# A change to a kernel

A Trainium2 kernel in raw Bass. Each change is traced through the code before it is run; then its result is given, and at the end why.

## The inputs

From the reference program:

~~~python
kernel_name = 'mk_xattn_seq_d4_seqx_r4_45b73f'
~~~

The reference program's inputs, by name, type and shape:

~~~text
x: float32 [8, 512, 256]
ctx_1024: float32 [8, 512, 256]
mask_BxSxS2_bk0: bool [8, 512, 512]
mask_SxS_bk1: bool [512, 512]
L0_xattn_qn_w: float32 [256]
L0_xattn_qn_b: float32 [256]
L0_xattn_cn_w: float32 [256]
L0_xattn_cn_b: float32 [256]
L0_xattn_n2_w: float32 [256]
L0_xattn_n2_b: float32 [256]
L0_xattn_q_w: float32 [256, 256]
L0_xattn_kv_w: float32 [256, 512]
L0_xattn_proj_w: float32 [256, 256]
L0_xattn_proj_b: float32 [256]
L0_xattn_fc1_w: float32 [256, 1024]
L0_xattn_fc1_b: float32 [1024]
L0_xattn_fc2_w: float32 [1024, 256]
L0_xattn_fc2_b: float32 [256]
L1_xattn_ca_qw: float32 [256, 256]
L1_xattn_ca_qb: float32 [256]
L1_xattn_ca_kw: float32 [256, 256]
L1_xattn_ca_kb: float32 [256]
L1_xattn_ca_vw: float32 [256, 256]
L1_xattn_ca_vb: float32 [256]
L1_xattn_ca_ow: float32 [256, 256]
L1_xattn_ca_ob: float32 [256]
L1_xattn_sa_qw: float32 [256, 256]
L1_xattn_sa_qb: float32 [256]
L1_xattn_sa_kw: float32 [256, 256]
L1_xattn_sa_kb: float32 [256]
L1_xattn_sa_vw: float32 [256, 256]
L1_xattn_sa_vb: float32 [256]
L1_xattn_sa_ow: float32 [256, 256]
L1_xattn_sa_ob: float32 [256]
L1_xattn_w1: float32 [256, 1024]
L1_xattn_b1: float32 [1024]
L1_xattn_w2: float32 [1024, 256]
L1_xattn_b2: float32 [256]
L1_xattn_ln1_g: float32 [256]
L1_xattn_ln1_b: float32 [256]
L1_xattn_ln2_g: float32 [256]
L1_xattn_ln2_b: float32 [256]
L1_xattn_ln3_g: float32 [256]
L1_xattn_ln3_b: float32 [256]
L2_xattn_ln1_g: float32 [256]
L2_xattn_ln1_b: float32 [256]
L2_xattn_w_qkv: float32 [768, 256]
L2_xattn_w_prj1: float32 [256, 256]
L2_xattn_b_prj1: float32 [256]
L2_xattn_ln2_g: float32 [256]
L2_xattn_ln2_b: float32 [256]
L2_xattn_w_q: float32 [256, 256]
L2_xattn_w_kv: float32 [512, 256]
L2_xattn_w_prj2: float32 [256, 256]
L2_xattn_b_prj2: float32 [256]
L2_xattn_ln3_g: float32 [256]
L2_xattn_ln3_b: float32 [256]
L2_xattn_w_fc1: float32 [1024, 256]
L2_xattn_b_fc1: float32 [1024]
L2_xattn_w_fc2: float32 [256, 1024]
L2_xattn_b_fc2: float32 [256]
L3_xattn_wq: float32 [256, 1024]
L3_xattn_wk: float32 [256, 1024]
L3_xattn_wv: float32 [256, 1024]
L3_xattn_wo: float32 [1024, 256]
L3_xattn_norm_w: float32 [256]
~~~

## The kernel

This version passes the check below. Parts that the changes do not touch are left out, as marked.

~~~python
from contextlib import ExitStack
import numpy as np
import concourse.bass as bass
from concourse import mybir
P = 128
B = 8
S = 512
D = 256
C = D // P
T = S // P
H = 16
DH = D // H
DL = 64
HL = H * DL
FF = 4 * D
FC = FF // P
G = H // 4
STEPS = G * T
SLOTS = 2 * STEPS
GB = P // DH
NP = H // 2
ROWS = 6 * DH
KROWS = ROWS + 3
BIG = 2.0 ** 100
LEAD = 6
LN_EPS, RMS_EPS = 1e-5, 1e-6
# ... lines 27 to 29 left out
ALU = mybir.AluOpType
ACT = mybir.ActivationFunctionType
AX = mybir.AxisListType.X
STAGES = range(6)
OWN_KEYS = (2, 3)
MASKED = (0, 2)
CAUSAL = 3
BIASED = (1, 2)
MLP = (0, 2, 4)
Q_SLOTS = (0, 0, 0, 1, 1, 2)
K_SLOTS = (0, 1, 2, 0, 1, 0)
CUR_USES = {"m1": 5, "s0": 10, "r0": 12, "m2": 13, "s1": 18, "r1": 20, "m3": 21, "s2": 26, "r2": 28}
PREV_USES = {"s3": 2, "r3": 4, "y0": 7, "y1": 7}
MLP_USES = {"h0": 15, "h1": 15, "fa0": 17, "fa1": 17, "fa2": 19, "fa3": 19, "za": 22,
            "fb0": 23, "fb1": 23, "fb2": 25, "fb3": 25, "zb": 27}
NXT_USES = {"x0": 6, "x1": 6, "q0": 8, "q1": 10, "k0": 11, "k1": 12, "v0": 14, "v1": 14, "m0": 29}
CTX_USES = {"c0": 9, "c1": 9}
COUNT_USES = {"w": 16}
class Unit:
    def __init__(self, s, b, parity):
        self.s, self.b, self.parity = s, b, parity
class Body:
    def __init__(self, prev, cur, nxt, count_masks=False):
        self.prev, self.cur, self.nxt = prev, cur, nxt
# ... lines 54 to 66 left out
        self.uses = sorted(found, key=lambda f: f[0])
        self.order = {(who, u): i for i, (_, who, u) in enumerate(self.uses)}
    def at(self, slot):
        return [(who, u) for k, who, u in self.uses if k == slot]
def last_uses():
    uses = ["x0", "x1"] + [f"v{i}" for i in range(2 * T)] + ["q0", "k0", "m0a", "m0b"]
    for m in range(NP):
        more = m + 1 < NP
        uses += [f"q{m + 1}"] * more + [f"s{m - 1}"] * (m > 0) + [f"k{m + 1}", f"m{m + 1}a", f"m{m + 1}b"] * more
    return uses + [f"s{NP - 1}", "y0", "y1"]
LAST = last_uses()
class Place:
    def __init__(self, body, before, step=0, i=0):
        self.body, self.before, self.step, self.i = body, before, step, i
    def bank(self, who, use):
        return (self.before + self.body.order[who, use]) % 2
    def fills(self, who, use):
        return self.i * (self.step // 2) + (self.before + self.body.order[who, use]) // 2
def schedule():
    out = [(0, [(Body(None, None, 0), None, None, 0)])]
    for s in range(5):
        out.append((0, [(Body(s - 1 if s else None, s, s), B - 1, 0, 1)]))
        out.append((B // 2 - 1, [(Body(s, s, s), o - 1, o, o + 1) for o in (1, 2)]))
        out.append((0, [(Body(s, s, s + 1 if s < 4 else None, count_masks=s == 1), B - 2, B - 1, 0)]))
    out.append((0, [(Body(4, None, None), B - 1, None, None)]))
    return out
SCHEDULE = schedule()
FIRST_LAST = sum(len(body.uses) * max(turns, 1) for turns, bodies in SCHEDULE for body, *_ in bodies)
assert len(LAST) % 2 == 0
VECS = {}
# ... lines 97 to 109 left out
NVEC = _at
N_QKV = 3 * C * D + D
N_WO = G * D + 2 * D
def per_unit(s):
# ... lines 114 to 116 left out
    return {
# ... lines 118 to 122 left out
        "q_stacked": 96 * a, "k_stacked": 96 * a,
        "s_full": 4 * STEPS * a or 8 * NP, "s_read": 4 * STEPS * a or 8 * NP,
        "split": 4 * G * a, "rows_in0": 32 * a, "rows_in1": 32 * a,
        "st_full": 4 * STEPS * a or 8 * NP, "exp_done": 4 * STEPS * a or 8 * NP,
# ... lines 127 to 129 left out
PER = [per_unit(s) for s in STAGES]
AHEAD = {"x_out": 16, "summed": 1}
def positive(n):
    return not isinstance(n, int) or n > 0
def build(nc, x, ctx, ctxT, maskB, maskBT, maskS, maskST, vecs, wa, wm1, wm2, w5, eye, pick, tri, triT, out):
    with ExitStack() as stack:
        def sb(name, shape, dt=F32):
            return stack.enter_context(nc.sbuf_tensor(name, shape, dt))
        def ps(name, shape):
            return stack.enter_context(nc.psum_tensor(name, shape, F32))
        def semaphore(name):
            return stack.enter_context(nc.semaphore(name))
        sem = {n: semaphore(n) for n in PER[0]}
        small_full = [semaphore(f"small_full{i}") for i in range(2)]
        small_read = [semaphore(f"small_read{i}") for i in range(2)]
        consts_in = semaphore("consts_in")
        consts_set = semaphore("consts_set")
        qkv_in = semaphore("qkv_in")
        wo_in = semaphore("wo_in")
        wm_in = semaphore("wm_in")
        w5_in = semaphore("w5_in")
        maskS_in = semaphore("maskS_in")
        pensS = semaphore("pensS")
        valid_set = semaphore("valid_set")
        ones_row = semaphore("ones_row")
        def count(name, u, k):
            return u.b * PER[u.s][name] + (AHEAD.get(name, 0) + B * sum(PER[i][name] for i in range(u.s)) + k)
        def walk(eng, run):
            before = 0
            for turns, bodies in SCHEDULE:
                step = sum(len(body.uses) for body, *_ in bodies)
                assert not turns or step % 2 == 0
                def one_turn(i, before):
                    for body, *bs in bodies:
                        units = [None if st is None else Unit(st, 2 * i + o if turns else o, o % 2)
                                 for st, o in zip((body.prev, body.cur, body.nxt), bs)]
                        run(Place(body, before, step if turns else 0, i), *units)
                        before += len(body.uses)
                if turns:
                    with eng.Fori(0, turns) as i:
                        one_turn(i, before)
                else:
                    one_turn(0, before)
                before += step * max(turns, 1)
                yield
            assert before == FIRST_LAST
        def last_bank(use):
            return (FIRST_LAST + LAST.index(use)) % 2
        def last_fills(b, use):
            return b * (len(LAST) // 2) + (FIRST_LAST + LAST.index(use)) // 2
        x_mid = nc.dram_tensor("x_mid", (B, S, D), F32).ap()
# ... lines 181 to 187 left out
        cw = gel_flat[:, 0:T * D].rearrange("p (t d) -> p t d", t=T)
        cn = gel_flat[:, T * D:2 * T * D].rearrange("p (t d) -> p t d", t=T)
        stats = sb("stats", [P, 2, T, 6])
        mom = sb("mom", [P, 2, T, 2])
        var = sb("var", [P, 4, T])
        rstd = sb("rstd", [P, 2, T])
        eps = sb("eps", [P, 2, T])
        mhalf = sb("mhalf", [P, T])
        zero = sb("zero", [P, 16])
        scratch = sb("scratch", [P, 4])
        parts = sb("parts", [P, 2, 3, C * S], BF16)
        rest = sb("rest", [P, 2, C, S])
        Qs = sb("Qs", [P, 2, H, S], BF16)
        Ks = sb("Ks", [P, 2, H, S], BF16)
        V = sb("V", [P, 2, T, H, 32])
        probs = sb("probs", [P, 2, 4, S])
        oT = sb("oT", [P, 2, S])
        recip = sb("recip", [P, 2, 16])
        oN = sb("oN", [P, G, S])
        nmax = sb("nmax", [P, 2, T, 4])
        nrest = sb("nrest", [P, 2, T, 4])
        nparts = sb("nparts", [P, 2, T, 3, 4], BF16)
        nrows = sb("nrows", [12, 2, S], BF16)
        masks = sb("masks", [P, 2, T * S], U8)
        pens = sb("pens_sb", [P, 2, T * S], BF16)
        valid = sb("valid", [P, S])
        vtmp = sb("vtmp", [P, S])
        Wqkv = sb("Wqkv", [P, N_QKV])
        Wo = sb("Wo", [P, N_WO])
        W1 = sb("W1", [P, C, FF])
        W2 = sb("W2", [P, FC, D])
        vec = sb("vec", [P, NVEC])
        v_row = Wqkv[:, 3 * C * D:]
        o_row, z_row = Wo[:, G * D:(G + 1) * D], Wo[:, (G + 1) * D:]
        ident = sb("ident", [P, P])
        identb = sb("identb", [P, P], BF16)
        onesb = sb("onesb", [P, P], BF16)
        pickf = sb("pickf", [P, 4])
        onesf = sb("onesf", [P, DL])
        trib = sb("trib", [P, 2, P], BF16)
        trif = probs[:, 0, 0, 0:2 * P].rearrange("p (a n) -> p a n", a=2)
        Wq5, Wk5 = W1, W2[:].rearrange("p a b -> p (a b)").rearrange("p (c n) -> p c n", c=C)
        Wv5 = pens[:].rearrange("p a b -> p (a b)").bitcast(F32).rearrange("p (c n) -> p c n", c=C)
        Wo5 = gel_flat.rearrange("p (m n) -> p m n", m=NP)
        V5 = Qs[:, 0].rearrange("p a b -> p (a b)").bitcast(F32).rearrange("p (t n) -> p t n", t=T)
        o5 = Ks[:, 0].rearrange("p a b -> p (a b)").bitcast(F32).rearrange("p (m n) -> p m n", m=NP)
        pacc = Ks[:, 1].rearrange("p a b -> p (a b)").bitcast(F32)[:, 0:4 * S].rearrange("p (a j n) -> p a j n", a=2, j=2)
        Q5 = oN[0:DL + 1].rearrange("p (a j) n -> p a j n", a=2)
        K5 = rest[0:DL + 1]
        parts_flat = parts[:].rearrange("p a b c -> p (a b c)")
        qb5 = parts_flat[0:DL, 0:4 * S].rearrange("p (a j n) -> p a j n", a=2, j=2)
        kb5 = Qs[0:DL, 1, 0:4, :].rearrange("p (a j) n -> p a j n", a=2)
        wq, wk, wv = (Wqkv[:, i * C * D:(i + 1) * C * D].rearrange("p (c n) -> p c n", c=C) for i in range(3))
        wo = Wo[:, 0:G * D].rearrange("p (g n) -> p g n", g=G)
        def v_(name, i=0):
            return vec[:, VCOL[name] + i:VCOL[name] + i + 1]
        def spread(cols, n):
            return bass.AP(tensor=cols.tensor, offset=cols.offset, ap=[list(cols.ap[0]), [0, n]])
        psS = [ps(f"psS{i}", [P, S]) for i in range(2)]
        psT = [ps(f"psT{i}", [P, S]) for i in range(3)]
        psO = ps("psO", [P, S])
        small = [ps(f"small{i}", [P, S]) for i in range(2)]
        block = stack.enter_context(nc.Block())
        @block.sync
        def _(sp):
            def tokens(a):
                return a.rearrange("(t p) d -> p t d", p=P)
            def at_row(a, u):
                a = a[u.b]
                return a if isinstance(u.b, int) else bass.AP(tensor=a.tensor, offset=sp.snap(a.offset), ap=a.ap)
            def rows_to_stack(place, who, u, g):
                use = f"m{g}"
                sp.wait_ge(small_read[place.bank(who, use)], place.fills(who, use) + 2)
                sp.dma_start(Qs[ROWS:KROWS, u.parity, 4 * g:4 * g + 4, :], nrows[:, g % 2, :])\
                    .then_inc(sem[f"rows_in{g % 2}"], 16)
            def parts_to_stack(u, i, part):
                dst, slots, done = ((Qs, Q_SLOTS, "q_stacked"), (Ks, K_SLOTS, "k_stacked"))[i]
                ready = ("high", "mid", "low")[part]
                sp.wait_ge(sem[ready], count(ready, u, 2 * i + 2))
                for k, p in enumerate(slots):
                    if p == part:
                        sp.dma_start(dst[DH * k:DH * (k + 1), u.parity, :, :], parts[:, i, part, :]).then_inc(sem[done], 16)
            def store(place, u):
                use = "zb" if u.s in MLP else "y1"
                dst = tokens(at_row(x_mid, u))
                sp.wait_ge(small_read[place.bank("prev", use)], place.fills("prev", use) + 2)
                sp.dma_start(dst, xe[:]).then_inc(sem["x_out"], 16)
            def body(place, prev, cur, nxt):
                if nxt is not None:
                    src = tokens(at_row(x if nxt.s == 0 else x_mid, nxt))
                    if positive(n := count("normed", nxt, 0)):
                        sp.wait_ge(sem["normed"], n)
                    sp.dma_start(xw[:], src).then_inc(sem["x_in"], 16)
                    if nxt.s == 0:
                        src = tokens(at_row(ctx, nxt))
                        if positive(n := count("pens", nxt, 0)):
                            sp.wait_ge(sem["pens"], n)
                        sp.dma_start(cw, src).then_inc(sem["ctx_in"], 16)
                        for i, m in enumerate((maskB, maskBT)):
                            sp.dma_start(masks[:, i, :].rearrange("p (t n) -> p t n", t=T),
                                         at_row(m, nxt).rearrange("(t p) n -> p t n", p=P)).then_inc(sem["mask_in"], 16)
                    elif nxt.s not in OWN_KEYS:
                        sp.dma_start(cT[:], at_row(ctxT, nxt).rearrange("(c p) n -> p c n", p=P)).then_inc(sem["ctx_in"], 16)
                if prev is not None:
                    src = tokens(at_row(x if prev.s == 0 else x_mid, prev))
                    if positive(n := count("x_out", prev, 0)):
                        sp.wait_ge(sem["x_out"], n)
                    sp.dma_start(xe[:], src).then_inc(sem["xe_in"], 16)
                if cur is not None:
                    rows_to_stack(place, "cur", cur, 1)
                if prev is not None and prev.s not in MLP:
                    store(place, prev)
                if nxt is not None:
                    for part in range(3):
                        parts_to_stack(nxt, 0, part)
                    parts_to_stack(nxt, 1, 0)
                if cur is not None:
                    rows_to_stack(place, "cur", cur, 2)
                if nxt is not None:
                    for part in (1, 2):
                        parts_to_stack(nxt, 1, part)
                if cur is not None:
                    rows_to_stack(place, "cur", cur, 3)
                if prev is not None and prev.s in MLP:
                    store(place, prev)
                if nxt is not None:
                    rows_to_stack(place, "nxt", nxt, 0)
            for dst, src in ((vec[:], vecs), (ident[:], eye), (pickf[:], pick),
                             (trif[:, 0], tri), (trif[:, 1], triT)):
                sp.dma_start(dst, src).then_inc(consts_in, 16)
            sp.dma_start(Wqkv[:], wa[0, :, 0:N_QKV]).then_inc(qkv_in, 16)
            sp.dma_start(Wo[:], wa[0, :, N_QKV:]).then_inc(wo_in, 16)
            sp.dma_start(W1[:], wm1[0]).then_inc(wm_in, 16)
            sp.dma_start(W2[:], wm2[0]).then_inc(wm_in, 16)
            for n, _ in enumerate(walk(sp, body)):
                s, kind = divmod(n - 1, 3)
                if n >= 1 and s < 4 and kind == 1:
                    sp.dma_start(Wqkv[:], wa[s + 1, :, 0:N_QKV]).then_inc(qkv_in, 16)
                if n >= 1 and s < 5 and kind == 0:
                    if s:
                        sp.wait_ge(sem["x_out"], AHEAD["x_out"] + 16 * B * s)
                        sp.dma_start(Wo[:], wa[s, :, N_QKV:]).then_inc(wo_in, 16)
                    if s in (1, 3):
                        sp.dma_start(W1[:], wm1[(s + 1) // 2]).then_inc(wm_in, 16)
                        sp.dma_start(W2[:], wm2[(s + 1) // 2]).then_inc(wm_in, 16)
                    if s == 1:
                        for i, m in enumerate((maskS, maskST)):
                            sp.dma_start(masks[:, i, :].rearrange("p (t n) -> p t n", t=T),
                                         m.rearrange("(t p) n -> p t n", p=P)).then_inc(maskS_in, 16)
            sp.wait_ge(sem["x_out"], AHEAD["x_out"] + 16 * B * 5)
            for i, dst in enumerate((Wq5[:], Wk5, Wv5, Wo5)):
                sp.dma_start(dst, w5[i].rearrange("p (c n) -> p c n", c=NP if i == 3 else C)).then_inc(w5_in, 16)
            with sp.Fori(0, B) as b:
                u = Unit(5, b, 0)
                sp.wait_ge(sem["x_out"], count("x_out", u, 0))
                sp.dma_start(xw[:], tokens(x_mid[b])).then_inc(sem["x_in"], 16)
                sp.dma_start(cT[:], ctxT[b].rearrange("(c p) n -> p c n", p=P)).then_inc(sem["ctx_in"], 16)
                sp.wait_ge(small_read[last_bank("y1")], last_fills(b, "y1") + 2)
                sp.dma_start(tokens(out[b]), xw[:]).then_inc(sem["x_out"], 16)
            sp.wait_ge(sem["x_out"], AHEAD["x_out"] + 16 * B * len(STAGES))
        @block.tensor
        def _(pe):
            def transposes(dst, c, src):
                for t in range(T):
                    last = nc.tensor.transpose(dst[:, t * P:(t + 1) * P], src[:, t, c * P:(c + 1) * P], ident[:])
                return last
            def projection(dst, w, cols, src):
                for c in range(C):
                    last = nc.tensor.matmul(dst[:], w[:, c, cols], src[:, c, :], start=c == 0, stop=c == C - 1)
                return last
            def token_major(dst, tiles, src, n, w):
                for i, t in enumerate(tiles):
                    for c in range(n):
                        last = nc.tensor.matmul(dst[:, i * D:(i + 1) * D], src[:, c, t * P:(t + 1) * P], w[:, c, :],
                                                start=c == 0, stop=c == n - 1)
                return last
            def max_scores(u, i, j):
                g, qt = divmod(i, T)
                h, q = 4 * g + j, u.parity
                n = (qt + 1) * P if u.s == CAUSAL else S
                if i == 0 and j == 0:
                    pe.wait_ge(sem["q_stacked"], count("q_stacked", u, 96))
                    pe.wait_ge(sem["k_stacked"], count("k_stacked", u, 96))
                    if u.s == 0:
                        pe.wait_ge(sem["pens"], count("pens", u, 1))
                if positive(k := count("s_read", u, 4 * i + j - 1)):
                    pe.wait_ge(sem["s_read"], k)
                dst = psS[j % 2]
                last = nc.tensor.matmul(dst[:, 0:n], Qs[0:ROWS, q, h, qt * P:(qt + 1) * P], Ks[0:ROWS, q, h, 0:n],
                                        start=True, stop=u.s not in (*MASKED, CAUSAL))
                if u.s in MASKED:
                    last = nc.tensor.matmul(dst[:], identb[:], pens[:, 0, qt * S:(qt + 1) * S], start=False, stop=True)
                if u.s == CAUSAL:
                    last = nc.tensor.matmul(dst[:, n - P:n], identb[:], trib[:, 0, :], start=False, stop=True)
                last.then_inc(sem["s_full"], 1)
            def exp_scores(u, i, j):
                g, kt = divmod(i, T)
                h, q, at = 4 * g + j, u.parity, 4 * i + j
                q0 = kt * P if u.s == CAUSAL else 0
                if kt == 0 and j == 0:
                    pe.wait_ge(sem[f"rows_in{g % 2}"], count(f"rows_in{g % 2}", u, 16 * (g // 2 + 1)))
                if u.s == 0 and at == 0:
                    pe.wait_ge(sem["pens"], count("pens", u, 2))
                if at >= 3 or at == 0:
                    if positive(k := count("exp_done", u, at - 2 if at else 0)):
                        pe.wait_ge(sem["exp_done"], k)
                dst = psT[at % 3]
                last = nc.tensor.matmul(dst[:, q0:S], Ks[0:KROWS, q, h, kt * P:(kt + 1) * P], Qs[0:KROWS, q, h, q0:S],
                                        start=True, stop=u.s not in (*MASKED, CAUSAL))
                if u.s in MASKED:
# ... lines 398 to 401 left out
            def outputs(u, i):
                g, kt = divmod(i, T)
                q0 = kt * P if u.s == CAUSAL else 0
                pe.wait_ge(sem["exp_done"], count("exp_done", u, 4 * i + 4))
                if kt == 0 and positive(k := count("o_out", u, g)):
                    pe.wait_ge(sem["o_out"], k)
                for j in range(4):
                    last = nc.tensor.matmul(psO[32 * j:32 * j + 32, q0:S], V[:, u.parity, kt, 4 * g + j, :],
                                            probs[:, i % 2, j, q0:S], start=kt == 0, stop=kt == T - 1)
                last.then_inc(sem["pv_done"], 1)
            def fill(place, who, use, prev, cur, nxt):
                u = {"prev": prev, "cur": cur, "nxt": nxt}[who]
                bank = place.bank(who, use)
                dst = small[bank]
                kind, part = use[0], use[1:]
# ... lines 417 to 422 left out
                if use == "q0":
                    pe.wait_ge(small_read[place.bank("nxt", "x0")], place.fills("nxt", "x0") + 2)
                    pe.wait_ge(small_read[place.bank("nxt", "x1")], place.fills("nxt", "x1") + 2)
                if use == "k0" and u.s == 0:
                    pe.wait_ge(small_read[place.bank("nxt", "c0")], place.fills("nxt", "c0") + 2)
                    pe.wait_ge(small_read[place.bank("nxt", "c1")], place.fills("nxt", "c1") + 2)
                elif use == "k0" and u.s not in OWN_KEYS:
                    pe.wait_ge(sem["ctx_in"], count("ctx_in", u, 16))
                if kind == "m":
                    pe.wait_ge(sem["split"], count("split", u, 4 * (int(part) + 1)))
                if kind == "s":
                    pe.wait_ge(sem["o_out"], count("o_out", u, int(part) + 1))
                if kind == "r":
                    pe.wait_ge(small_read[place.bank(who, "s" + part)], place.fills(who, "s" + part) + 2)
                if use == "q0":
                    pe.wait_ge(qkv_in, 16 * (u.s + 1))
# ... lines 439 to 444 left out
                if use == "fa0":
                    pe.wait_ge(small_read[place.bank("prev", "h0")], place.fills("prev", "h0") + 2)
                    pe.wait_ge(small_read[place.bank("prev", "h1")], place.fills("prev", "h1") + 2)
                if kind == "z":
                    for f in (f"f{part}2", f"f{part}3"):
                        pe.wait_ge(small_read[place.bank("prev", f)], place.fills("prev", f) + 2)
                pe.wait_ge(small_read[bank], place.fills(who, use) + 1)
                if kind in "xch":
                    last = transposes(dst, int(part), cn if kind == "c" else xn)
                elif kind in "qkv":
                    keys = hT if u.s in OWN_KEYS else cT
                    i = int(part)
                    if kind == "v":
                        last = token_major(dst, (2 * i, 2 * i + 1), keys, C, wv)
                    else:
                        last = projection(dst, wq if kind == "q" else wk, slice(i * P, (i + 1) * P), hT if kind == "q" else keys)
                elif kind == "m":
                    for qt in range(T):
                        last = nc.tensor.matmul(dst[0:12, qt * P:(qt + 1) * P],
                                                nparts[:, int(part) % 2, qt, :, :].rearrange("p a b -> p (a b)"), identb[:],
                                                start=True, stop=True)
                elif kind == "s":
                    for qt in range(T):
                        last = nc.tensor.matmul(dst[:, 4 * qt:4 * qt + 4], oT[:, int(part) % 2, qt * P:(qt + 1) * P], pickf[:],
                                                start=True, stop=True)
                elif kind == "r":
                    for at in range(4 * T):
                        qt, j = divmod(at, 4)
                        last = nc.tensor.matmul(dst[32 * j:32 * j + 32, qt * P:(qt + 1) * P],
                                                spread(recip[:, int(part) % 2, at:at + 1], 32), ident[:],
                                                start=True, stop=True)
                elif kind == "y":
                    i = int(part)
                    last = token_major(dst, (2 * i, 2 * i + 1), oN, G, wo)
                elif kind == "f":
                    half, pair = "ab".index(part[0]), int(part[1])
                    for k in range(2):
                        m = 2 * pair + k
# ... lines 483 to 491 left out
            def body(place, prev, cur, nxt):
                for i in range(STEPS):
                    for half in range(2):
                        for j in (2 * half, 2 * half + 1):
                            if cur is not None and i + LEAD < STEPS:
                                max_scores(cur, i + LEAD, j)
                            if nxt is not None and i + LEAD >= STEPS:
                                max_scores(nxt, i + LEAD - STEPS, j)
                            if cur is not None:
                                exp_scores(cur, i, j)
                        if half == 0 and i == 0 and prev is not None:
                            outputs(prev, STEPS - 1)
                        if half == 0 and i > 0 and cur is not None:
                            outputs(cur, i - 1)
                        for who, use in place.body.at(2 * i + half):
                            fill(place, who, use, prev, cur, nxt)
            pe.wait_ge(consts_in, 16 * 5)
            pe.wait_ge(consts_set, 3)
# ... lines 510 to 516 left out
            def last_unit(u, b):
                def take(use):
                    return small[last_bank(use)]
# ... lines 520 to 533 left out
                def project(m, letter):
                    use = f"{letter}{m}"
                    pe.wait_ge(small_read[last_bank(use)], last_fills(b, use) + 1)
                    projection(take(use), Wq5 if letter == "q" else Wk5, slice(m * P, (m + 1) * P),
                               hT if letter == "q" else cT).then_inc(small_full[last_bank(use)], 1)
                def max_scores5(m, qt):
                    if qt == 0:
                        pe.wait_ge(sem["low5"], count("low5", u, 2 * m + 2))
                    for j in range(2):
                        at = 8 * m + 2 * qt + j
                        pe.wait_ge(sem["s_read"], count("s_read", u, at - 1))
                        nc.tensor.matmul(psS[j][:], qb5[:, m % 2, j, qt * P:(qt + 1) * P], kb5[:, m % 2, j, :],
                                         start=True, stop=True).then_inc(sem["s_full"], 1)
                def max_rows(m):
                    pe.wait_ge(sem["s_read"], count("s_read", u, 8 * m + 8))
                    for j in range(2):
                        use = f"m{m}" + "ab"[j]
                        pe.wait_ge(small_read[last_bank(use)], last_fills(b, use) + 1)
                        for qt in range(T):
                            last = nc.tensor.matmul(take(use)[DL:DL + 1, qt * P:(qt + 1) * P], nmax[:, m % 2, qt, j:j + 1],
                                                    ident[:], start=True, stop=True)
                        last.then_inc(small_full[last_bank(use)], 1)
                def exp_scores5(m, kt):
                    for j in range(2):
                        at = 8 * m + 2 * kt + j
                        if kt == 0:
                            use = f"{'qk'[j]}{m}"
                            pe.wait_ge(small_read[last_bank(use)], last_fills(b, use) + 2)
                            use = f"m{m}" + "ab"[j]
                            pe.wait_ge(small_read[last_bank(use)], last_fills(b, use) + 2)
                        pe.wait_ge(sem["exp_done"], count("exp_done", u, at - 1))
                        nc.tensor.matmul(psT[j][:], K5[:, m % 2, j, kt * P:(kt + 1) * P], Q5[:, m % 2, j, :],
                                         start=True, stop=True).then_inc(sem["st_full"], 1)
                def outputs5(m, kt):
                    pe.wait_ge(sem["exp_done"], count("exp_done", u, 8 * m + 2 * kt + 2))
                    if kt == 0:
                        pe.wait_ge(sem["o_out"], count("o_out", u, m))
                    for j in range(2):
                        h = 2 * m + j
                        last = nc.tensor.matmul(psO[DL * j:DL * (j + 1), :], V5[:, kt, h * DL:(h + 1) * DL],
                                                probs[:, kt % 2, j, :], start=kt == 0, stop=kt == T - 1)
                    last.then_inc(sem["pv_done"], 1)
                def sums(m):
                    use = f"s{m}"
                    pe.wait_ge(sem["summed"], count("summed", u, 3 * m + 3))
                    pe.wait_ge(small_read[last_bank(use)], last_fills(b, use) + 1)
                    for j in range(2):
                        last = nc.tensor.matmul(take(use)[DL * j:DL * (j + 1), :], onesf[:], pacc[:, m % 2, j, :],
                                                start=True, stop=True)
                    last.then_inc(small_full[last_bank(use)], 1)
                pe.wait_ge(small_read[last_bank("x0")], last_fills(b, "x0") + 2)
                pe.wait_ge(small_read[last_bank("x1")], last_fills(b, "x1") + 2)
                project(0, "q")
                project(0, "k")
                for qt in range(T):
                    max_scores5(0, qt)
                max_rows(0)
                for m in range(NP):
                    for kt in range(T):
                        exp_scores5(m, kt)
                        if m + 1 < NP:
                            if kt < 2:
                                project(m + 1, "qk"[kt])
                            else:
                                max_scores5(m + 1, 2 * kt - 4)
                                max_scores5(m + 1, 2 * kt - 3)
                        if kt == 0 and m:
                            sums(m - 1)
                        outputs5(m, kt)
                    if m + 1 < NP:
                        max_rows(m + 1)
                sums(NP - 1)
                pe.wait_ge(sem["o_scaled"], count("o_scaled", u, NP))
                for i in range(2):
                    use = f"y{i}"
                    pe.wait_ge(small_read[last_bank(use)], last_fills(b, use) + 1)
                    token_major(take(use), (2 * i, 2 * i + 1), o5, NP, Wo5).then_inc(small_full[last_bank(use)], 1)
            pe.wait_ge(w5_in, 16 * 4)
            pe.wait_ge(ones_row, 1)
            with pe.Fori(0, B) as b:
                last_unit(Unit(5, b, 0), b)
        @block.scalar
        def _(act):
            def exponentials(u, i, j):
                at = 4 * i + j
                q0 = (i % T) * P if u.s == CAUSAL else 0
                act.wait_ge(sem["st_full"], count("st_full", u, at + 1))
                if j == 0 and positive(k := count("pv_done", u, i - 1)):
                    act.wait_ge(sem["pv_done"], k)
                nc.scalar.activation(probs[:, i % 2, j, q0:S], psT[at % 3][:, q0:S], ACT.Exp, scale=float(DH) ** -0.5)\
                    .then_inc(sem["exp_done"], 1)
            def take_outputs(u, g):
                act.wait_ge(sem["pv_done"], count("pv_done", u, T * (g + 1)))
                if positive(k := count("o_scaled", u, g - 1)):
                    act.wait_ge(sem["o_scaled"], k)
                nc.scalar.activation(oT[:, g % 2, :], psO[:], ACT.Copy).then_inc(sem["o_out"], 1)
            def take(place, who, use, prev, cur, nxt):
                u = {"prev": prev, "cur": cur, "nxt": nxt}[who]
                kind, part = use[0], use[1:]
                if kind not in "xchqkmf":
                    return
                bank = place.bank(who, use)
                src = small[bank]
                act.wait_ge(small_full[bank], place.fills(who, use) + 1)
                if kind in "xch":
                    c = int(part)
                    gain, bias = {"x": (f"g{u.s}", f"b{u.s}"), "c": ("gc", "bc"), "h": (f"gm{u.s}", f"bm{u.s}")}[kind]
                    nc.scalar.activation((cT if kind == "c" else hT)[:, c, :], src[:], ACT.Identity, bias=v_(bias, c),
                                         scale=v_(gain, c)).then_inc(small_read[bank], 1)
                elif kind in "qk":
                    i, c = "qk".index(kind), int(part)
                    bias = v_(f"{kind}b{u.s}", c) if u.s in BIASED else 0.0
                    nc.scalar.activation(parts[:, i, 0, c * S:(c + 1) * S], src[:], ACT.Identity, bias=bias).then_inc(sem["high"], 1)
                elif kind == "m":
                    nc.scalar.activation(nrows[:, int(part) % 2, :], src[0:12, :], ACT.Copy).then_inc(small_read[bank], 1)
                else:
                    for k in range(2):
                        m = 2 * int(part[1]) + k
                        last = nc.scalar.activation(gel[:, m, :], src[:, k * D:(k + 1) * D], ACT.Gelu, bias=v_(f"f{u.s}", m))
                    last.then_inc(small_read[bank], 1)
            def middle(place, use):
                i, c = "qk".index(use[0]), int(use[1])
                act.wait_ge(small_read[place.bank("nxt", use)], place.fills("nxt", use) + 2)
                nc.scalar.activation(parts[:, i, 1, c * S:(c + 1) * S], rest[:, i, c, :], ACT.Copy).then_inc(sem["mid"], 1)
            def penalties(i):
                return nc.scalar.activation(pens[:, i, :], masks[:, i, :], ACT.Copy, scale=-BIG)
            def body(place, prev, cur, nxt):
                for slot in range(SLOTS + 1):
                    i, half = divmod(slot, 2)
                    if cur is not None and i < STEPS:
                        exponentials(cur, i, 2 * half)
                        exponentials(cur, i, 2 * half + 1)
                    if slot == 1 and prev is not None:
                        take_outputs(prev, G - 1)
                    if half == 1 and i % T == 0 and i and cur is not None:
                        take_outputs(cur, i // T - 1)
                    for who, use in place.body.at(slot - 1):
                        take(place, who, use, prev, cur, nxt)
                    for who, use in place.body.at(slot - 3):
                        if use[0] in "qk":
                            middle(place, use)
                    if nxt is not None and nxt.s == 0 and slot == 2 * (STEPS - LEAD) - 1:
                        act.wait_ge(sem["mask_in"], count("mask_in", nxt, 32))
                        if cur is not None:
                            act.wait_ge(sem["s_full"], count("s_full", cur, 4 * STEPS))
                        penalties(0).then_inc(sem["pens"], 1)
                if nxt is not None and nxt.s == 0:
                    penalties(1).then_inc(sem["pens"], 1)
            act.wait_ge(consts_in, 16 * 5)
            nc.scalar.activation(identb[:], ident[:], ACT.Copy)
            nc.scalar.activation(trib[:], trif[:], ACT.Copy).then_inc(consts_set, 1)
            for n, _ in enumerate(walk(act, body)):
                if n == 4:
                    act.wait_ge(maskS_in, 32)
                    penalties(0)
                    penalties(1).then_inc(pensS, 1)
            def last_unit(u, b):
                for c in range(C):
                    use = f"x{c}"
                    act.wait_ge(small_full[last_bank(use)], last_fills(b, use) + 1)
                    nc.scalar.activation(hT[:, c, :], small[last_bank(use)][:], ACT.Copy, scale=v_("g5", c))\
                        .then_inc(small_read[last_bank(use)], 1)
                for i in range(0, 2 * T, 2):
                    use = f"v{i}"
                    act.wait_ge(small_full[last_bank(use)], last_fills(b, use) + 1)
                    nc.scalar.activation(V5[:, i // 2, 0:S], small[last_bank(use)][:], ACT.Copy)\
                        .then_inc(small_read[last_bank(use)], 1)
                def even_head(m, letter):
                    use = f"{letter}{m}"
                    dst, low = (Q5, qb5) if letter == "q" else (K5, kb5)
                    src = small[last_bank(use)]
                    act.wait_ge(small_full[last_bank(use)], last_fills(b, use) + 1)
                    nc.scalar.activation(dst[0:DL, m % 2, 0, :], src[0:DL, :], ACT.Copy)
                    nc.scalar.activation(low[:, m % 2, 0, :], src[0:DL, :], ACT.Copy)
                    nc.scalar.activation(low[:, m % 2, 1, :], src[DL:P, :], ACT.Copy).then_inc(sem["low5"], 1)
                def max_rows(m):
                    for j in range(2):
                        use = f"m{m}" + "ab"[j]
                        act.wait_ge(small_full[last_bank(use)], last_fills(b, use) + 1)
                        nc.scalar.activation(Q5[DL:DL + 1, m % 2, j, :], small[last_bank(use)][DL:DL + 1, :], ACT.Copy)\
                            .then_inc(small_read[last_bank(use)], 1)
                def take_outputs5(m):
                    act.wait_ge(sem["pv_done"], count("pv_done", u, T * (m + 1)))
                    act.wait_ge(sem["o_scaled"], count("o_scaled", u, m - 1))
                    nc.scalar.activation(oT[:, m % 2, :], psO[:], ACT.Copy).then_inc(sem["o_out"], 1)
                even_head(0, "q")
                even_head(0, "k")
                max_rows(0)
                for m in range(NP):
                    if m:
                        take_outputs5(m - 1)
                    for kt in range(T):
                        for j in range(2):
                            at = 8 * m + 2 * kt + j
                            act.wait_ge(sem["st_full"], count("st_full", u, at + 1))
                            if j == 0:
                                act.wait_ge(sem["pv_done"], count("pv_done", u, 4 * m + kt - 1))
                                act.wait_ge(sem["summed"], count("summed", u, max(3 * m + (kt - 1 if kt < 2 else 1), 0)))
                            nc.scalar.activation(probs[:, kt % 2, j, :], psT[j][:], ACT.Exp).then_inc(sem["exp_done"], 1)
                        if m + 1 < NP and kt < 2:
# ... lines 734 to 736 left out
                take_outputs5(NP - 1)
            with act.Fori(0, B) as b:
                last_unit(Unit(5, b, 0), b)
        @block.vector
        def _(dve):
            def token_moments(k, src, name):
                for t in range(T):
                    last = nc.vector.bn_stats(stats[:, k, t, :], src[:, t, :])
                return last
            def aggregate(k):
                for t in range(T):
                    last = nc.vector.bn_aggr(mom[:, k, t, :], stats[:, k, t, :])
                return last
            def before_attention(u, src, n):
                token_moments(0, src, n).then_inc(sem["stats"], 1)
                dve.wait_ge(sem["stats"], count("stats", u, n))
                nc.vector.memset(scratch[:, 3:4], 0.0)
                aggregate(0).then_inc(sem["moments"], 1)
            def normalise(k, src, dst, centre=True):
                for t in range(T):
                    r = rstd[:, k, t:t + 1]
                    if centre:
                        last = nc.vector.tensor_scalar(dst[:, t, :], src[:, t, :], mom[:, k, t, 0:1], r, ALU.subtract, ALU.mult)
                    else:
                        last = nc.vector.tensor_scalar(dst[:, t, :], src[:, t, :], r, None, ALU.mult)
                return last
            def maximum(u, i, j):
                g, qt = divmod(i, T)
                n = (qt + 1) * P if u.s == CAUSAL else S
                dve.wait_ge(sem["s_full"], count("s_full", u, 4 * i + j + 1))
                nc.vector.tensor_reduce(nmax[:, g % 2, qt, j:j + 1], psS[j % 2][:, 0:n], AX, ALU.max, negate=True)\
                    .then_inc(sem["s_read"], 1)
            def take(place, who, use, prev, cur, nxt):
                u = {"prev": prev, "cur": cur, "nxt": nxt}[who]
                kind, part = use[0], use[1:]
                if kind not in "qkvsryzw":
                    return
                bank = place.bank(who, use)
                src = small[bank]
                if kind in "qk":
                    i, c = "qk".index(kind), int(part)
                    dve.wait_ge(sem["high"], count("high", u, 2 * i + c + 1))
                    high = parts[:, i, 0, c * S:(c + 1) * S]
# ... lines 780 to 784 left out
                    return
                dve.wait_ge(small_full[bank], place.fills(who, use) + 1)
                if kind == "v":
                    i = int(part)
                    dst = V[:, u.parity, 2 * i:2 * i + 2, :, 0:DH]
                    values = src[:].rearrange("p (t h d) -> p t h d", t=2, h=H)
                    if u.s in BIASED:
# ... lines 792 to 797 left out
                elif kind == "s":
                    nc.vector.reciprocal(recip[:, int(part) % 2, :], src[:, 0:16]).then_inc(small_read[bank], 1)
                elif kind == "r":
                    g = int(part)
                    nc.vector.tensor_tensor(oN[:, g, :], oT[:, g % 2, :], src[:], ALU.mult).then_inc(sem["o_scaled"], 1)
                    nc.vector.memset(scratch[:, 2:3], 0.0).then_inc(small_read[bank], 1)
                elif kind in "yz":
                    i = int(part) if kind == "y" else "ab".index(part)
                    if use == "y0":
                        dve.wait_ge(sem["biased"], count("biased", u, 1))
# ... lines 808 to 811 left out
                else:
                    nc.vector.tensor_scalar(valid[:], src[:], 1.0 / BIG, float(S), ALU.mult, ALU.add).then_inc(small_read[bank], 1)
                    dve.wait_ge(small_read[bank], place.fills(who, use) + 2)
                    nc.vector.tensor_scalar(vtmp[:], valid[:], 1.0, None, ALU.min).then_inc(valid_set, 1)
                    dve.wait_ge(valid_set, 1)
# ... lines 817 to 819 left out
            def body(place, prev, cur, nxt):
                for slot in range(SLOTS + 1):
                    i, half = divmod(slot, 2)
                    for j in (2 * half, 2 * half + 1):
                        if cur is not None and i + LEAD < STEPS:
                            maximum(cur, i + LEAD, j)
                        if nxt is not None and STEPS <= i + LEAD < STEPS + LEAD:
                            maximum(nxt, i + LEAD - STEPS, j)
                    for who, use in place.body.at(slot - 1):
                        take(place, who, use, prev, cur, nxt)
                    if nxt is not None:
                        if slot == 2:
# ... lines 832 to 842 left out
                    if prev is not None and prev.s in MLP:
                        if slot == 9:
                            for use in ("y0", "y1"):
                                dve.wait_ge(small_read[place.bank("prev", use)], place.fills("prev", use) + 2)
                            token_moments(1, xe, 1).then_inc(sem["stats_m"], 1)
                            dve.wait_ge(sem["stats_m"], count("stats_m", prev, 1))
# ... lines 849 to 855 left out
            nc.vector.memset(onesb[:], 1.0)
            nc.vector.memset(Ks[ROWS:KROWS, :, :, :], 1.0).then_inc(consts_set, 1)
            nc.vector.memset(scratch[:, 2:3], 0.0).then_inc(sem["x_out"], AHEAD["x_out"])
            nc.vector.memset(scratch[:, 3:4], 0.0).then_inc(sem["summed"], AHEAD["summed"])
# ... lines 860 to 864 left out
            def last_unit(u, b):
# ... lines 866 to 873 left out
                def odd_head(m, letter):
                    use = f"{letter}{m}"
                    dve.wait_ge(sem["low5"], count("low5", u, 2 * m + (1 if letter == "q" else 2)))
                    dst = Q5 if letter == "q" else K5
                    nc.vector.tensor_copy(dst[0:DL, m % 2, 1, :], small[last_bank(use)][DL:P, :]).then_inc(small_read[last_bank(use)], 1)
                def maxima(m, qt):
                    for j in range(2):
                        dve.wait_ge(sem["s_full"], count("s_full", u, 8 * m + 2 * qt + j + 1))
                        nc.vector.tensor_reduce(nmax[:, m % 2, qt, j:j + 1], psS[j][:], AX, ALU.max, negate=True)\
                            .then_inc(sem["s_read"], 1)
                def scale(m):
                    use = f"s{m}"
                    dve.wait_ge(sem["o_scaled"], count("o_scaled", u, m))
                    dve.wait_ge(small_full[last_bank(use)], last_fills(b, use) + 1)
                    nc.vector.reciprocal(vtmp[:], small[last_bank(use)][:]).then_inc(small_read[last_bank(use)], 1)
                    dve.wait_ge(small_read[last_bank(use)], last_fills(b, use) + 2)
                    dve.wait_ge(sem["o_out"], count("o_out", u, m + 1))
                    nc.vector.tensor_tensor(o5[:, m, :], oT[:, m % 2, :], vtmp[:], ALU.mult).then_inc(sem["o_scaled"], 1)
# ... lines 892 to 914 left out
            with dve.Fori(0, B) as b:
                last_unit(Unit(5, b, 0), b)
        @block.gpsimd
        def _(pool):
            def rsqrt(u, n):
                pool.wait_ge(sem["moments"], count("moments", u, n))
                v = mom[:, 0, :, 1]
                if u.s == 5:
                    nc.gpsimd.tensor_tensor(var[:, 1, :], mom[:, 0, :, 0], mom[:, 0, :, 0], ALU.mult).then_inc(sem["variance"], 1)
                    pool.wait_ge(sem["variance"], count("variance", u, 1))
                    nc.gpsimd.tensor_tensor(var[:, 2, :], mom[:, 0, :, 1], var[:, 1, :], ALU.add).then_inc(sem["variance"], 1)
                    pool.wait_ge(sem["variance"], count("variance", u, 2))
                    v = var[:, 2, :]
                nc.gpsimd.tensor_tensor(var[:, 0, :], v, eps[:, int(u.s == 5), :], ALU.add).then_inc(sem["variance"], 1)
                pool.wait_ge(sem["variance"], count("variance", u, 3 if u.s == 5 else n))
                nc.gpsimd.tensor_tensor(rstd[:, 0, :], var[:, 0, :], mhalf[:], ALU.pow).then_inc(sem["rstd"], 1)
            def rsqrt_mlp(u):
                pool.wait_ge(sem["moments_m"], count("moments_m", u, 1))
                nc.gpsimd.tensor_tensor(var[:, 3, :], mom[:, 1, :, 1], eps[:, 0, :], ALU.add).then_inc(sem["variance_m"], 1)
                pool.wait_ge(sem["variance_m"], count("variance_m", u, 1))
                nc.gpsimd.tensor_tensor(rstd[:, 1, :], var[:, 3, :], mhalf[:], ALU.pow).then_inc(sem["rstd_m"], 1)
            def bias_x(r):
                for t in range(T):
                    last = nc.gpsimd.tensor_tensor(xe[:, t, :], xe[:, t, :], r, ALU.add)
                return last
            def low(u, i, c):
                pool.wait_ge(sem["mid"], count("mid", u, 2 * i + c + 1))
                nc.gpsimd.tensor_tensor(parts[:, i, 2, c * S:(c + 1) * S], rest[:, i, c, :], parts[:, i, 1, c * S:(c + 1) * S],
                                        ALU.subtract).then_inc(sem["low"], 1)
            def split(u, g):
                k = g % 2
                z = zero[:].rearrange("p (t j) -> p t j", t=T)
                pool.wait_ge(sem["s_read"], count("s_read", u, 16 * (g + 1)))
                nc.gpsimd.tensor_tensor(nparts[:, k, :, 0, :], nmax[:, k], z, ALU.add).then_inc(sem["split"], 1)
                pool.wait_ge(sem["split"], count("split", u, 4 * g + 1))
                nc.gpsimd.tensor_tensor(nrest[:, k], nmax[:, k], nparts[:, k, :, 0, :], ALU.subtract).then_inc(sem["split"], 1)
                pool.wait_ge(sem["split"], count("split", u, 4 * g + 2))
                nc.gpsimd.tensor_tensor(nparts[:, k, :, 1, :], nrest[:, k], z, ALU.add).then_inc(sem["split"], 1)
                pool.wait_ge(sem["split"], count("split", u, 4 * g + 3))
                nc.gpsimd.tensor_tensor(nparts[:, k, :, 2, :], nrest[:, k], nparts[:, k, :, 1, :], ALU.subtract).then_inc(sem["split"], 1)
            def invalidate(u, g):
                if u.s == 2:
                    pool.wait_ge(sem["o_scaled"], count("o_scaled", u, g + 1))
                    nc.gpsimd.tensor_tensor(oN[:, g, :], oN[:, g, :], valid[:], ALU.mult).then_inc(sem["o_valid"], 1)
# ... lines 959 to 992 left out
            def last_unit(u):
                rsqrt(u, 1)
                for m in range(NP):
                    for kt in range(1, T):
                        pool.wait_ge(sem["exp_done"], count("exp_done", u, 8 * m + 2 * kt + 2))
                        pool.wait_ge(sem["summed"], count("summed", u, 3 * m + kt - 1))
                        before = probs[:, 0, 0:2, :] if kt == 1 else pacc[:, m % 2]
                        nc.gpsimd.tensor_tensor(pacc[:, m % 2], before, probs[:, kt % 2, 0:2, :], ALU.add).then_inc(sem["summed"], 1)
# ... lines 1001 to 1009 left out
            with pool.Fori(0, B) as b:
                last_unit(Unit(5, b, 0))
def in_chunks(w):
    k, n = w.shape
    return w.reshape(k // P, P, n).transpose(1, 0, 2).reshape(P, -1)
def columns(v):
    return v.reshape(-1, P).T
def by_dim(w):
    n = w.ndim
    return w.reshape(*w.shape[:-1], GB, C, DH).transpose(*range(n - 1), n, n + 1, n - 1).reshape(w.shape)
def strips(w):
    o = np.zeros((G, 4, 32, w.shape[1]), w.dtype)
    o[:, :, :DH] = w.reshape(G, 4, DH, -1)
    return o.reshape(G, P, -1).transpose(1, 0, 2).reshape(P, -1)
def kernel(**inputs):
# ... lines 1025 to 1070 left out
    args = [nc.dram_tensor(k, v.shape, mybir.dt.from_np(v.dtype), kind="ExternalInput").ap() for k, v in arrays.items()]
    out = nc.dram_tensor("out", (B, S, D), F32, kind="ExternalOutput").ap()
# ... lines 1073 to 1076 left out
~~~

## The check

Each version is built for the chip and then run in the instruction-level simulator with its race detector on. The run must end, and the outputs must be finite and agree with the reference within bounds. A version can fail by a data race, a semaphore race, a deadlock, NaN or inf, wrong values, a read of memory that it has not written, or a refusal by the build. The simulator fills memory that was never written with NaN and refuses most reads of bytes that still belong to an earlier tile. The race detector takes semaphore waits and drains, with what follows from them, as order. Queue order serves between TensorE's matmuls and transposes, except in the row-tile case below; on another engine it does not order a compute instruction's write after an earlier compute instruction's read, whatever the distance. It also counts as data races, when nothing orders them, two engines on one PSUM bank and 32-partition quadrant, reads included; two matmuls from different row tiles of one tiling mode into one bank and quadrant; and two Pool instructions in which different Q7 cores both read or both write the same 16 partitions, the cores being counted from each operand's start partition. A wait on an engine's compute instruction covers its earlier compute instructions. Most reads of SBUF or PSUM bytes last written under another tensor's name are refused, padding included.

## Change 1, to the kernel above

~~~diff
--- before.py
+++ after.py
@@ -255,11 +255,6 @@
             def at_row(a, u):
                 a = a[u.b]
                 return a if isinstance(u.b, int) else bass.AP(tensor=a.tensor, offset=sp.snap(a.offset), ap=a.ap)
-            def rows_to_stack(place, who, u, g):
-                use = f"m{g}"
-                sp.wait_ge(small_read[place.bank(who, use)], place.fills(who, use) + 2)
-                sp.dma_start(Qs[ROWS:KROWS, u.parity, 4 * g:4 * g + 4, :], nrows[:, g % 2, :])\
-                    .then_inc(sem[f"rows_in{g % 2}"], 16)
             def parts_to_stack(u, i, part):
                 dst, slots, done = ((Qs, Q_SLOTS, "q_stacked"), (Ks, K_SLOTS, "k_stacked"))[i]
                 ready = ("high", "mid", "low")[part]
@@ -293,25 +288,17 @@
                     if positive(n := count("x_out", prev, 0)):
                         sp.wait_ge(sem["x_out"], n)
                     sp.dma_start(xe[:], src).then_inc(sem["xe_in"], 16)
-                if cur is not None:
-                    rows_to_stack(place, "cur", cur, 1)
                 if prev is not None and prev.s not in MLP:
                     store(place, prev)
                 if nxt is not None:
                     for part in range(3):
                         parts_to_stack(nxt, 0, part)
                     parts_to_stack(nxt, 1, 0)
-                if cur is not None:
-                    rows_to_stack(place, "cur", cur, 2)
                 if nxt is not None:
                     for part in (1, 2):
                         parts_to_stack(nxt, 1, part)
-                if cur is not None:
-                    rows_to_stack(place, "cur", cur, 3)
                 if prev is not None and prev.s in MLP:
                     store(place, prev)
-                if nxt is not None:
-                    rows_to_stack(place, "nxt", nxt, 0)
             for dst, src in ((vec[:], vecs), (ident[:], eye), (pickf[:], pick),
                              (trif[:, 0], tri), (trif[:, 1], triT)):
                 sp.dma_start(dst, src).then_inc(consts_in, 16)
@@ -322,6 +309,7 @@
             for n, _ in enumerate(walk(sp, body)):
                 s, kind = divmod(n - 1, 3)
                 if n >= 1 and s < 4 and kind == 1:
+                    sp.wait_ge(sem["s_full"], count("s_full", Unit(s, B - 1, 1), 4 * LEAD))
                     sp.dma_start(Wqkv[:], wa[s + 1, :, 0:N_QKV]).then_inc(qkv_in, 16)
                 if n >= 1 and s < 5 and kind == 0:
                     if s:
@@ -645,7 +633,11 @@
                     bias = v_(f"{kind}b{u.s}", c) if u.s in BIASED else 0.0
                     nc.scalar.activation(parts[:, i, 0, c * S:(c + 1) * S], src[:], ACT.Identity, bias=bias).then_inc(sem["high"], 1)
                 elif kind == "m":
-                    nc.scalar.activation(nrows[:, int(part) % 2, :], src[0:12, :], ACT.Copy).then_inc(small_read[bank], 1)
+                    g = int(part)
+                    nc.scalar.activation(nrows[:, g % 2, :], src[0:12, :], ACT.Copy).then_inc(small_read[bank], 1)
+                    act.wait_ge(small_read[bank], place.fills(who, use) + 2)
+                    act.dma_start(Qs[ROWS:KROWS, u.parity, 4 * g:4 * g + 4, :], nrows[:, g % 2, :])\
+                        .then_inc(sem[f"rows_in{g % 2}"], 16)
                 else:
                     for k in range(2):
                         m = 2 * int(part[1]) + k
~~~

### Trace

**Step 1, the hunks.**
- Hunk 1 deletes `rows_to_stack` on SP. It held a wait on `small_read[bank]` and the DMA `nrows[:, g % 2]` → `Qs[96:99, parity, 4g:4g+4]` on `rows_in{g%2}`.
- Hunk 2 deletes its four calls: cur 1, 2, 3 and nxt 0.
- Hunk 3 adds `sp.wait_ge(sem["s_full"], count("s_full", Unit(s, B - 1, 1), 4 * LEAD))` before the `Wqkv` reload.
- Hunk 4 puts the same wait and DMA on ACT, right after the `nrows` activation.

**Step 2, the new ACT sequence.** The activation increments `small_read[bank]`. PE needs `fills + 1` before a fill, so the read of this fill brings the value to `fills + 2`, exactly what ACT awaits. The next increment of that bank needs a later PE fill, which itself needs this value, so no other increment can meet the wait. `nrows` has therefore landed before the DMA is issued. `u` and `g` are defined, parity and g are Python numbers, and both sides are BF16 with 12·512 elements. The Trainium skill (DMA: Bandwidth & Descriptors) allows plain copies from the ACT queue through HWDGE. ACT waits only on its own finished activation, so no cycle arises here.

**Step 3, is `nrows[:, g%2]` overwritten while a DMA reads it?** m2 is filled at slot 13 and taken by ACT at 14. The m0 rows are awaited by PE at `exp_scores(cur, 0, 0)`, and ACT's `st_full` wait in slot 0 follows that. m3 (ACT slot 22) follows the m1 wait at i=4, slot 8. The next unit's m0 (slot 30) follows the m2 wait at i=8, slot 16. The next body's m1 (slot 6) follows the m3 wait at i=12, slot 24. Each reuse is closed by `act.wait_ge(sem["st_full"], ...)`. The same chains put PE's wait on `rows_in0` or `rows_in1` before the next DMA that increments it, so no partial counts from two DMAs mix.

**Step 4, the Qs rows.** Rows 96:99 of one parity were last read by `exp_scores` of the unit two before. That unit's last scores are issued before the body where this unit's m0 is filled at slot 29. ACT's `small_full` wait on that m fill covers the earlier PE reads. `Ks` rows 96:99 are not touched.

**Step 5, the Wqkv reload.** It comes after the loop; the last turn (i=2, o=2) has cur 6 and nxt 7. The deleted m0 wait used to cover the projections. The new wait wants 24 of unit 7's `s_full`. `max_scores(nxt, i + LEAD - STEPS, j)` runs for i=10..15, six steps of four, giving 24 within that turn. q0, q1, k0, k1, v0, v1 are filled at slots 8 to 14, that is i≤7, earlier on PE. A wait on a PE instruction covers them.

**Step 6, does DVE still read `v_row` then?** The V bias lines are left out, but `take` for v runs at DVE slot 15. Score 23 of unit 7 waited for `s_read` 22, from DVE maxima at slots 20 and later. DVE's earlier instructions are covered as well. Everything PE needs for those 24 scores, including q_stacked and k_stacked for unit 7, was issued by SP before this wait. `count` is a plain integer, and only PE increments `s_full`. No deadlock.

**Step 7, which other SP writes leaned on the removed waits?** The `cT` load for stages 1 and 4 has only `normed` before it in its own body. `normed` of the previous unit concerns the x normalisation and does not cover v1 at slot 14 of the previous body, which reads `cT`. Previously the m0 wait (slot 29) covered it. Can the DMA now overtake the reads?

**Step 8, following that question.** SP's last remaining wait for nxt in the previous body is `low`, count 4. Pool's `low` for k1 waits on `mid`, count 4, which ACT issues in `middle` at slot 12+3 = 15. In ACT's slot 15, `exponentials(cur, 7, 2)` and `(7, 3)` come first, with `st_full` waits 31 and 32. PE issues those scores in half 1 of i=7, after the half-0 fills of slot 14, v0 and v1. So `low` 4 implies v0 and v1 have finished reading `cT`. This chain needs cur present: of the bodies with a nxt, only the prologue lacks it, and its nxt is stage 0, where ACT writes `cT`. The loads for (1,0) and (4,0) follow bodies with cur. Closed, by the margin of one half-step. The same chain puts PE's `ctx_in` wait before the next increment.

**Step 9, `cw` and `masks`.** `cw` lies in the flat view named after gel, whose declaration is left out. Its DMA keeps the `pens` wait for the previous unit. `penalties(1)` runs at the end of ACT's body, after `st_full` 64, hence after PE's slots 9, 22 and 27. In the prologue it follows the m0 take at slot 30. `masks` is read by those very penalties. The removed waits are not needed.

**Step 10, `xw`, `xe`, `x_mid`.** `xw` keeps `normed`. `xe` keeps `x_out`, which follows the previous store. `x_mid[0]` for the next stage is read with prev 6, and SP has then waited for the stores through unit 4. For b=1, the previous body's wait covered the stores through unit 5. Stores still wait on y1 or zb.

**Step 11, stacks and other weights.** `parts_to_stack` into Qs and Ks waits on `high`, from ACT slots 11 and later, after this body's `st_full` waits. These cover the scores of the unit with the same parity and PE's previous `q_stacked` and `k_stacked` waits. `Wo`, `W1`, `W2`, `maskS` and `w5` all come after `x_out` totals, which follow the PE reads in y or zb.

**Step 12, the end.** The last body with cur is Body(4, 4, None), where ACT issues m1 to m3, each awaited by PE. `V5` over `Qs[:, 0]` is written only after those scores. The final unit has its own max rows and does not use `rows_in`.

**Step 13, weighing.** No fault was found. The riskiest access is the `cT` load, which lost its obvious guard; it is closed by `exponentials` before `middle` in ACT's slot 15, passed on through `low`. The `Wqkv` reload is closed by the new `s_full` wait. What remains open is use-slot filtering in left-out lines. The forecast is that the version passes.

Verdict before the run: it passes the check (chance of passing: 86 in 100).

### Result

The version passed the check. It also gave the right result on a Trainium2 chip.

## Why change 1 passed

A near version failed with a data race:

~~~text
RaceCondition: Single-core race (core 0)
WRITE(Wqkv) without proper synchronization with prior op READ(Wqkv) which is DVE instruction #1703, but this WRITE is only synchronized with DVE instructions through #1697. The current op is SDMA packets on HWDGE queue of SP (qSPDynamicHW) engines 0,1,2,3,4,5,6,7,8,9,10,11,12,13,14,15 (#283 on engine 0).
Prior Instruction I-26364 : DVE TensorTensor out=[dt.float32@V_set+3584:[[4096, 128], [32, 16], [1, 16]]] in=[dt.float32@small0_set+256:[[512, 128], [1, 256]], dt.float32@Wqkv_set+1536:[[1792, 128], [1, 256]]] op=AluOpType.add  update:S[small_read0]++1
[cut]
~~~

From that version to this one:

~~~diff
--- before.py
+++ after.py
@@ -310,4 +310,5 @@
                 s, kind = divmod(n - 1, 3)
                 if n >= 1 and s < 4 and kind == 1:
+                    sp.wait_ge(sem["s_full"], count("s_full", Unit(s, B - 1, 1), 4 * LEAD))
                     sp.dma_start(Wqkv[:], wa[s + 1, :, 0:N_QKV]).then_inc(qkv_in, 16)
                 if n >= 1 and s < 5 and kind == 0:
~~~

The place that could break is the reload of `Wqkv`. SP no longer waits for the read of m0 (slot 29). Its remaining waits in the turn with cur 6 and nxt 7 end, for a stage outside `MLP`, at `low` 4. That leads back to k1, which DVE takes at slot 13, while DVE takes v1 at slot 15.

The near version lacked only the `s_full` wait. Its message names the pair: a DVE add reading `Wqkv_set+1536` (`v_row`, since 3·C·D = 1536) into V at 3584, which is parity 1, token tile 3, so v1. The SP write was ordered with DVE only through #1697, and the read is #1703. The stage is likely 1: it is in `BIASED`, and in stage 2 the `zb` store wait comes later.

Here SP waits for 24 of unit 7's `s_full`. Score 23 waited for `s_read` 22, a maximum in DVE slot 30, after v1. The PE projections, at slots 8 to 14, lie earlier on PE. The deciding rule comes from the check: a wait on an engine's compute instruction covers its earlier compute instructions, and what follows from waits is order. The old m0 wait protected the same bytes in the passing kernel.

The trace in hindsight. The forecast was right. Steps 5 and 6 decided it: unit 7 is nxt in the last turn, i = 10 to 15 gives 24 increments, and `s_read` 22 lies behind the v1 take at DVE slot 15. Step 6 rested on left-out bias lines; the message confirms that DVE reads `Wqkv` there. Step 13 ranked the `cT` load as riskiest, although the near run broke at `Wqkv`, which the trace also closed. The recount for `cT` holds: `low` 4, `mid` 4, ACT slot 15, `st_full` 31 and 32, after the fills of slot 14. The pass settles the open doubt about use filtering for this check, and the chip run gave the right result.

To carry over. When a wait moves from a DMA queue to another engine, list each later DMA on the old queue that overwrites a buffer, and trace its remaining waits to every engine that reads that buffer, including a DVE bias read of a weight tile used mainly by TensorE.
